# A change to a kernel

A Trainium2 kernel in raw Bass. Each change is traced through the code before it is run; then its result is given, and at the end why.

## The inputs

From the reference program:

~~~python
kernel_name = 'mk_rec_standalone_d1_rec_r8_ea7a4e'
_drawn_inputs = setup_inputs
def setup_inputs(seed: int=0):
    np.random.seed(seed)
    _w = jnp.asarray
    def _rec_inputs():
        import jax
        import jax.numpy as jnp
        _rk = jax.random.key(seed)
        r_input = -0.000520686 + 1.00062 * jax.random.normal(jax.random.fold_in(_rk, 1), (512, 64, 16), jnp.float32)
        return r_input
    r_input = _rec_inputs()
    def _L0_rec_setup():
        import jax, jax.numpy as jnp
        import numpy as np
        BATCH, FIELDS, EMBED = (256, 64, 16)
        LAYERS = [128, 128, 128]
        key = jax.random.key(seed)
        ks = jax.random.split(key, 7)
        inp = {'input': jax.random.normal(ks[0], (BATCH, FIELDS, EMBED), dtype=jnp.float32)}
        in_ch = [FIELDS * FIELDS, FIELDS * LAYERS[0], FIELDS * LAYERS[1]]
        for i, (cin, cout) in enumerate(zip(in_ch, LAYERS)):
            scale = 1.0 / np.sqrt(cin)
            inp[f'W{i}'] = jax.random.uniform(ks[1 + 2 * i], (cout, cin), jnp.float32, -scale, scale)
            inp[f'b{i}'] = jax.random.uniform(ks[2 + 2 * i], (cout,), jnp.float32, -scale, scale)
        return inp
    _L0_rec_all = _L0_rec_setup()
    _L0_rec_in = {k: v for k, v in _L0_rec_all.items() if k in ('W0', 'b0', 'W1', 'b1', 'W2', 'b2')}
    del _L0_rec_all
    return {'r_input': r_input, 'L0_rec_W0': _L0_rec_in['W0'], 'L0_rec_b0': _L0_rec_in['b0'], 'L0_rec_W1': _L0_rec_in['W1'], 'L0_rec_b1': _L0_rec_in['b1'], 'L0_rec_W2': _L0_rec_in['W2'], 'L0_rec_b2': _L0_rec_in['b2']}
def setup_inputs(seed=0):
    import zlib
    import numpy as np
    out = dict(_drawn_inputs(seed))
    spreads = {}
    factors = {}
    for name, (base, spread) in spreads.items():
        noise = np.random.default_rng([zlib.crc32(name.encode()), seed]).standard_normal(out[name].shape)
        drawn = base * np.exp(spread * noise) if base else spread * noise
        out[name] = jnp.asarray(drawn.astype(out[name].dtype))
    for name, factor in factors.items():
        out[name] = (out[name] * factor).astype(out[name].dtype)
    return out
~~~

## The kernel

This version passes the check below. Parts that the changes do not touch are left out, as marked.

~~~python
from contextlib import ExitStack
import concourse.bass as bass
from concourse import mybir
F32 = mybir.dt.float32
F32R = mybir.dt.float32r
ALU = mybir.AluOpType
ACT = mybir.ActivationFunctionType
AX = mybir.AxisListType
B, F, D = 512, 64, 16
O = 128
P = 128
L = 3
TILE_B = P // D
HALF = P // 2
HALF_B = TILE_B // 2
TILES = 4
GROUP = TILES * P
GROUP_B = TILES * TILE_B
GROUPS = B // GROUP_B
QUARTERS = 4
QG = GROUPS // QUARTERS
QB = B // QUARTERS
ZT = F // 4 + 1
ZLAST = F // 2
ZCOPIES = 3
UPPER_LOWER, LOWER_UPPER = slice(ZLAST, 2 * ZLAST), slice(2 * ZLAST, 3 * ZLAST)
ZSLOTS = 6
ZPARTS = 4
CF = 4
CHUNK = CF * O
CHUNKS = F // CF
YB = 4
HELPED = (1, 4, 6, 9, 12, 14)
HN = len(HELPED)
SUMMED = tuple(c for c in range(CHUNKS) if c not in HELPED)
SN = CF * len(SUMMED)
HSLOTS = 3
POOL_STEPS = HN + 1
X2H_AT, X2L_AT = 8, 10
LAYER2_AT = 14
OWN_AT = 11
BDL_AT = (11, 13, 15, 15)
QUARTER_PARTS = 8
QUARTER_AT = [CHUNKS + 2 + k for k in range(QUARTER_PARTS)]
LOWER_AT = 4
SUM_AT = 6
FIELDS_LOWER_AT = (9, 14)
AHEAD_AT = [9 + t * 46 // (ZT - 1) for t in range(ZT)]
PARTS_BEFORE = 5
LOWER_BEFORE = 4
TURN_AT = 30
SPLIT_AT = AHEAD_AT[-1] + 1
LOWER_AFTER = 3
W2_AT = 10
W1_LEAD = 3
W2_LOADED_AT = 13
POOL_PAIRS = 17
PRODUCTS_AT = ((2, 1, 1, 1, 1, 0), (1, 1, 1, 1, 1, 0), (1, 1, 1, 1, 1, 0), (1, 0, 0, 0, 0, 0))
def zslot(t):
    return t % ZSLOTS
def last_in(t, slots):
    return max(range(t % slots, ZT, slots))
def cin_kernel(nc, x, w0, b0, w1, b1, w2, b2, out):
    with ExitStack() as ctx:
        def sb(name, shape, dt=F32):
            return ctx.enter_context(nc.sbuf_tensor(name, shape, dt))
        def ps(name, shape):
            return ctx.enter_context(nc.psum_tensor(name, shape, F32))
        def sem(name):
            return ctx.enter_context(nc.semaphore(name))
        w1h = sb("w1h", [P, CHUNKS, CHUNK], F32R)
        w1l = sb("w1l", [P, CHUNKS, CHUNK], F32R)
        w2t = sb("w2t", [P, F, O])
        gram = sb("gram", [P, F, QB])
        w0h = sb("w0h", [P, ZT, O], F32R)
        w0l = sb("w0l", [P, ZT - 1, O], F32R)
        z = sb("z", [P, ZSLOTS, GROUP])
        zh = sb("zh", [P, ZPARTS, GROUP], F32R)
        zl = sb("zl", [P, ZPARTS, GROUP], F32R)
        xg = sb("xg", [P, GROUP])
        x1h = sb("x1h", [P, GROUP], F32R)
        x1l = sb("x1l", [P, GROUP], F32R)
        x0t = sb("x0t", [P, TILES, F])
        x0th = sb("x0th", [P, TILES, F], F32R)
        x0tl = sb("x0tl", [P, TILES, F])
        bdh = sb("bdh", [P, 2, HALF_B, F], F32R)
        bdl = sb("bdl", [P, 2, HALF_B, F], F32R)
        acc = sb("acc", [P, 2, CF, O])
        prod = sb("prod", [P, HSLOTS, CF, O])
        pacc = sb("pacc", [P, CF, O])
        x2 = sb("x2", [P, 2, O])
        x2h = sb("x2h", [P, 2, O], F32R)
        x2l = sb("x2l", [P, 2, O], F32R)
        own_r = sb("own_r", [P, TILE_B], F32R)
        ident = sb("ident", [P, P])
        own = sb("own", [P, TILE_B])
        own_half = sb("own_half", [P, HALF_B])
# ... lines 98 to 103 left out
        sums0, sums1 = sums[:, 0], sums[:, 1]
# ... lines 105 to 112 left out
        l0 = ps("l0", [P, GROUP])
        l2p = ps("l2p", [P, 2, CHUNK])
        xt = ps("xt", [P, TILES, F])
        s1 = l2p[:, 1, HALF_B * F:HALF_B * F + TILE_B]
        l2 = xt[:].rearrange("p t f -> p (t f)")[:, 0:QB]
        w0_loaded = sem("w0_loaded")
        w1_loaded = sem("w1_loaded")
# ... lines 120 to 127 left out
        wh_made = sem("wh_made")
        w2_turned = sem("w2_turned")
        w2_kept = sem("w2_kept")
        xg_loaded = sem("xg_loaded")
        b_loaded = [sem(f"b_loaded{i}") for i in range(ZSLOTS)]
        z_made = sem("z_made")
        zh_made = sem("zh_made")
        zl_made = sem("zl_made")
        z_used = sem("z_used")
        xt_made = sem("xt_made")
        x0t_made = sem("x0t_made")
        own_made = sem("own_made")
        x0tl_made = sem("x0tl_made")
        bdh_made = sem("bdh_made")
        bdl_made = sem("bdl_made")
        x2h_made = sem("x2h_made")
        x2l_made = sem("x2l_made")
        x1h_made = sem("x1h_made")
        x1l_made = sem("x1l_made")
        l0_used = sem("l0_used")
        y_made = sem("y_made")
        y_used = [sem(f"y_used{i}") for i in range(YB)]
        acc_step = sem("acc_step")
        prod_made = sem("prod_made")
        pool_step = sem("pool_step")
        x2_made = sem("x2_made")
        l2p_made = sem("l2p_made")
        l2p_used = sem("l2p_used")
# ... lines 156 to 161 left out
        W0_STEPS = -(-ZT // 4)
        def steps_before(lead):
            steps = [("w0", r, r % YB) for r in range(W0_STEPS)]
            for i in range(CHUNKS + lead):
                if i < CHUNKS:
                    steps.append(("w1", i, i % YB))
                steps += [("l0", t, None) for t in range(ZT) if t * CHUNKS // ZT == i - lead]
            return steps
        PREP, PE_PREP = steps_before(0), steps_before(W1_LEAD)
        def turned_in(steps):
            return sum(what != "l0" for what, _, _ in steps)
        def uses(steps, bank):
            return sum(b == bank for _, _, b in steps)
        def weights(of_w0, of_w1, what, r, bank):
            if what == "w1":
                return of_w1[:, r, :], y[bank][:]
            if r < W0_STEPS - 1:
                return of_w0[:, 4 * r:4 * r + 4, :], y[bank][:].rearrange("p (t o) -> p t o", o=O)
            rows = slice(0, z_rows(ZT - 1)) if of_w0 is w0h else UPPER_LOWER
            return w0h[rows, ZT - 1, :], y[bank][rows, 0:O]
        def z_rows(t):
            return P if t < ZT - 1 else ZCOPIES * ZLAST
        def tile_added(tile):
            return SN * tile + 2 * SN
        def x2_ready(tile):
            return tile + 3
        def layer2_ready(tile):
            return tile + 3
        def pool_at(tile, step):
            return POOL_STEPS * tile + (POOL_STEPS + 1 + step)
        FIRST, LAST = slice(0, TILES - 1), slice(TILES - 1, TILES)
        def columns(tiles):
            return slice(tiles.start * P, tiles.stop * P)
        def groups(engine, body):
            body(0, "first")
            with engine.Fori(1, GROUPS - 1) as n:
                body(n, "inner")
            body(GROUPS - 1, "last")
        block = ctx.enter_context(nc.Block())
        @block.sync
        def _(sp):
            def front(n, first):
                if first:
                    rows = x[0:GROUP_B]
                else:
                    rows = x[bass.ds(n * GROUP_B, GROUP_B), :, :]
                    sp.wait_ge(z_made, ZT * n)
                    sp.wait_ge(xt_made, n)
                for half in range(2):
                    sp.dma_start(xg[half * F:(half + 1) * F, :].rearrange("f (b d) -> f b d", d=D),
                                 rows.rearrange("b f d -> f b d")).then_inc(xg_loaded, 16)
                sp.wait_ge(xg_loaded, 32 * n + 32)
                for t in range(ZT):
                    if t >= ZSLOTS:
                        sp.wait_ge(zl_made, ZT * n + (t - ZSLOTS + 1))
                    elif not first:
                        sp.wait_ge(zl_made, ZT * (n - 1) + (last_in(t, ZSLOTS) + 1))
                    shift, slot = 2 * t, zslot(t)
                    if t < ZT - 1:
                        for half in range(2):
                            sp.dma_start(z[half * F:(half + 1) * F, slot, :],
                                         xg[shift + half:shift + half + F, :]).then_inc(b_loaded[slot], 16)
                    else:
                        rows = z_rows(t)
                        sp.dma_start(z[0:rows, slot, :], xg[shift:shift + rows, :]).then_inc(b_loaded[slot], 32)
            front(0, True)
            with sp.Fori(1, GROUPS) as n:
# ... lines 229 to 261 left out
            def product(n, t):
                slot, rows = zslot(t), z_rows(t)
                of_group = len(range(slot, ZT, ZSLOTS))
                pool.wait_ge(b_loaded[slot], 32 * (of_group * n + t // ZSLOTS + 1))
                nc.gpsimd.tensor_tensor(z[0:rows, slot, :], z[0:rows, slot, :], xg[0:rows, :],
                                        ALU.mult).then_inc(z_made, 1)
            def add_products(tile, h):
                pool.wait_ge(prod_made, HN * tile + (HN + h + 1))
                pool.wait_ge(pool_step, pool_at(tile, h - 1))
                if h == 1:
                    pool.wait_ge(x2_made, x2_ready(tile - 1))
                    nc.gpsimd.tensor_tensor(pacc[:], prod[:, 0], prod[:, 1], ALU.add).then_inc(pool_step, 1)
                else:
                    nc.gpsimd.tensor_tensor(pacc[:], pacc[:], prod[:, h % HSLOTS], ALU.add).then_inc(pool_step, 1)
            def combine(tile, slot):
                pool.wait_ge(acc_step, tile_added(tile))
                pool.wait_ge(pool_step, pool_at(tile, HN - 1))
                nc.gpsimd.tensor_tensor(pacc[:], pacc[:], acc[:, slot], ALU.add).then_inc(pool_step, 1)
                pool.wait_ge(pool_step, pool_at(tile, HN))
                nc.gpsimd.tensor_tensor(pacc[:, 0:2], pacc[:, 0:2], pacc[:, 2:4], ALU.add).then_inc(pool_step, 1)
                pool.wait_ge(pool_step, pool_at(tile, HN + 1))
                pool.wait_ge(l2p_made, layer2_ready(tile - 2))
                nc.gpsimd.tensor_tensor(x2[:, slot], pacc[:, 0], pacc[:, 1], ALU.add).then_inc(x2_made, 1)
# ... lines 285 to 288 left out
                    def products(step):
                        if kind != "last":
                            for _ in range(PRODUCTS_AT[j][step]):
                                product(n + 1, next(ahead))
# ... lines 293 to 305 left out
        def _(act):
            act.sem_inc(l2p_used, 1)
            act.sem_inc(l2_used, 1)
            act.sem_inc(prod_made, HN)
            def load(to, of, loaded):
                part = F * O // 8
                for k in range(8):
                    act.dma_start(to[:, k * part:(k + 1) * part], of[:, k * part:(k + 1) * part]).then_inc(loaded, 16)
            act.dma_start(w0raw, w0).then_inc(w0_loaded, 16)
            act.dma_start(b0c[:], b0.rearrange("(p a) -> p a", a=1)).then_inc(bias_loaded, 16)
            act.dma_start(b2c[:], b2.rearrange("(p a) -> p a", a=1)).then_inc(bias_loaded, 16)
            act.dma_start(b1r[:], b1.rearrange("(a o) -> a o", a=1).to_broadcast((P, O))).then_inc(bias_loaded, 16)
            load(w1raw, w1, w1_loaded)
            def upper_product(n, t):
                rows = z_rows(t)
                act.wait_ge(z_made, ZT * n + t + 1)
                if t >= ZPARTS:
                    act.wait_ge(z_used, ZT * n + (t - ZPARTS + 1))
                elif not isinstance(n, int) or n > 0:
                    act.wait_ge(z_used, ZT * (n - 1) + (last_in(t, ZPARTS) + 1))
                nc.scalar.copy(zh[0:rows, t % ZPARTS, :], z[0:rows, zslot(t), :]).then_inc(zh_made, 1)
            def fields(n, tiles, first):
                act.wait_ge(xt_made, n + 1)
                if not first:
                    act.wait_ge(acc_step, tile_added((n - 1) * TILES + (tiles.stop - 1)))
                    act.wait_ge(prod_made, HN * TILES * n - HN * TILES + HN * (tiles.stop + 1))
                    act.wait_ge(x0tl_made, 2 * n + (1 if tiles == LAST else 0) - 1)
                nc.scalar.copy(x0th[:, tiles, :], xt[:, tiles, :])
                nc.scalar.copy(x0t[:, tiles, :], xt[:, tiles, :]).then_inc(x0t_made, 1)
            def upper(n, tiles, first):
                if tiles == FIRST:
                    act.wait_ge(z_used, ZT * n + ZT)
                else:
                    act.wait_ge(x1l_made, 2 * n + 1)
                    if not first:
                        act.wait_ge(y_made, CHUNKS * TILES * n)
                nc.scalar.activation(x1h[:, columns(tiles)], l0[:, columns(tiles)], ACT.Identity,
                                     bias=b0c[:, 0:1]).then_inc(x1h_made, 1)
            def upper_x2(tile, slot):
                act.wait_ge(x2_made, x2_ready(tile))
                nc.scalar.copy(x2h[:, slot], x2[:, slot]).then_inc(x2h_made, 1)
            def lower_row(tile, n, j, b):
                if b == 0:
                    act.wait_ge(x0tl_made, 2 * n + (2 if j == TILES - 1 else 1))
                    act.wait_ge(l2p_made, layer2_ready(tile - 2))
                    act.wait_ge(own_made, 1)
                ins = nc.scalar.activation(bdl[:, j % 2, b, :], x0tl[:, j, :], ACT.Copy, scale=own_half[:, b:b + 1])
                if b == HALF_B - 1:
                    ins.then_inc(bdl_made, 1)
            def layer2_out(tile, to):
                act.wait_ge(l2p_made, layer2_ready(tile))
                nc.scalar.copy(gram[:, :, bass.ds(to, TILE_B)].rearrange("p f (k b) -> p f k b", k=2),
                               l2p[:, :, 0:HALF_B * F].rearrange("p k (b f) -> p f k b", f=F))
                nc.scalar.copy(sums1[:, bass.ds(tile * TILE_B, TILE_B)], s1).then_inc(l2p_used, 1)
            def quarter_out(q):
                act.wait_ge(l2_made, q)
                nc.scalar.activation(sums2_from_1[:, bass.ds(q * QB, QB)], l2, ACT.Identity,
                                     bias=b2d[:, 0:1]).then_inc(l2_used, 1)
            def w2_out(c):
                act.wait_ge(w2_turned, c + 1)
                nc.scalar.copy(w2t[:, CF * c:CF * c + CF, :], l2p[:, c % 2, :].rearrange("p (f o) -> p f o", o=O)) \
                    .then_inc(w2_kept, 1)
            def body(n, kind):
                act.wait_ge(x0t_made, 2 * n + 1)
                for e in range(TILES * CHUNKS):
                    j, c = divmod(e, CHUNKS)
# ... lines 372 to 376 left out
                    if e == CHUNKS * (TILES - 1):
                        act.wait_ge(x0t_made, 2 * n + 2)
                    if c in HELPED:
                        multiply(tile, j, c)
                    if kind == "first" and W2_AT <= e - 1 < W2_AT + CHUNKS:
                        w2_out(e - 1 - W2_AT)
                    if c == X2H_AT and (kind != "first" or j > 0):
                        upper_x2(tile - 1, (j - 1) % 2)
                    for b, at in enumerate(BDL_AT):
                        if at == c:
                            lower_row(tile, n, j, b)
                    if c == LAYER2_AT + 1 and (kind != "first" or j > 0):
                        before = (n * TILES + (j - 1) + QG * TILES) % (QG * TILES) if kind != "first" else j - 1
                        layer2_out(tile - 1, before * TILE_B)
                    if e == QUARTER_AT[-1] + 1 and kind == "inner":
                        with act.If_eq(act.to_reg(n % QG), 0):
                            quarter_out(n // QG)
                    if e + PARTS_BEFORE in AHEAD_AT and kind != "last":
                        upper_product(n + 1, AHEAD_AT.index(e + PARTS_BEFORE))
                    if e == SPLIT_AT and kind != "last":
                        upper(n + 1, FIRST, False)
                        fields(n + 1, FIRST, False)
            def multiply(tile, j, c):
                h = HELPED.index(c)
                act.wait_ge(y_made, CHUNKS * tile + c + 1)
                before = (h - HSLOTS) % HN
                act.wait_ge(pool_step, pool_at(tile, max(before, 1) - (POOL_STEPS if h < HSLOTS else 0)))
                for k in range(CF):
                    f = CF * c + k
                    last = nc.scalar.activation(prod[:, h % HSLOTS, k, :], y[c % YB][:, k * O:(k + 1) * O],
                                                ACT.Copy, scale=x0t[:, j, f:f + 1])
                last.then_inc(prod_made, 1)
            act.wait_ge(bias_loaded, 48)
            for k, (what, r, bank) in enumerate(PREP):
                if what == "l0":
                    upper_product(0, r)
                    continue
                if (what, r) == ("w1", W2_LOADED_AT):
                    load(w2raw, w2, w2_loaded)
                act.wait_ge(prep_made, turned_in(PREP[:k]) + 1)
                part, of = weights(w0h, w1h, what, r, bank)
                nc.scalar.copy(part, of).then_inc(wh_made, 1)
            for tiles in (FIRST, LAST):
                fields(0, tiles, True)
                upper(0, tiles, True)
            act.wait_ge(bias_made, 1)
            groups(act, body)
            upper_x2(GROUPS * TILES - 1, 1)
            layer2_out(GROUPS * TILES - 1, (QG * TILES - 1) * TILE_B)
            quarter_out(QUARTERS)
            for r in range(0, B // P, 2):
                act.wait_ge(turned, r + 1)
                nc.scalar.copy(outs[:, r, :], y[r][:, 0:L * O]).then_inc(outs_made[0], 1)
        @block.vector
        def _(dve):
            dve.sem_inc(acc_step, SN)
            dve.wait_ge(w0_loaded, 16)
            nc.vector.tensor_copy(w0pair[:, 0:F], w0raw[:, 0:F * F:F + 1])
            for r in range(W0_STEPS):
                shifts = range(max(8 * r, 1), min(8 * r + 8, POOL_PAIRS))
                if shifts:
                    pair_weights(nc.vector.tensor_tensor, shifts).then_inc(pair_made, 1)
            dve.wait_ge(bias_loaded, 48)
            nc.vector.tensor_scalar(b0d[:], b0c[:], float(D), None, ALU.mult)
            nc.vector.tensor_scalar(b2d[:], b2c[:], float(D), None, ALU.mult).then_inc(bias_made, 1)
            def lower_product(n, t):
                rows, slot = z_rows(t), t % ZPARTS
                dve.wait_ge(zh_made, ZT * n + t + 1)
                if t == ZT - 1:
                    part = zh[LOWER_UPPER, slot, :]
                    nc.vector.tensor_tensor(part, z[LOWER_UPPER, zslot(t), :], part.bitcast(F32),
                                            ALU.subtract).then_inc(zl_made, 1)
                    return
                nc.vector.tensor_tensor(zl[0:rows, slot, :], z[0:rows, zslot(t), :],
                                        zh[0:rows, slot, :].bitcast(F32), ALU.subtract).then_inc(zl_made, 1)
            def own_rows(tile, j):
                dve.wait_ge(l2p_made, layer2_ready(tile - 2))
                dve.wait_ge(own_made, 1)
                shape = [P, HALF_B, F]
                nc.vector.tensor_tensor(bdh[:, j % 2], x0th[:, j, :].bitcast(F32).unsqueeze(1).to_broadcast(shape),
                                        own_half[:].unsqueeze(2).to_broadcast(shape), ALU.mult).then_inc(bdh_made, 1)
            def lower_fields(n, tiles, first):
                dve.wait_ge(x0t_made, 2 * n + (1 if tiles == FIRST else 2))
                if not first:
                    dve.wait_ge(bdl_made, TILES * (n - 1) + tiles.stop)
                nc.vector.tensor_tensor(x0tl[:, tiles, :], x0t[:, tiles, :], x0th[:, tiles, :].bitcast(F32),
                                        ALU.subtract).then_inc(x0tl_made, 1)
            def lower_x2(tile, slot):
                dve.wait_ge(x2h_made, tile + 1)
                nc.vector.tensor_tensor(x2l[:, slot], x2[:, slot], x2h[:, slot].bitcast(F32),
                                        ALU.subtract).then_inc(x2l_made, 1)
            def lower(n, tiles):
                dve.wait_ge(x1h_made, 2 * n + (1 if tiles == FIRST else 2))
                cols = columns(tiles)
                nc.vector.scalar_tensor_tensor(out=x1l[:, cols], in0=l0[:, cols], scalar=b0c[:, 0:1],
                                               in1=x1h[:, cols].bitcast(F32), op0=ALU.add,
                                               op1=ALU.subtract).then_inc(x1l_made, 1)
            def sum_elements(n):
                to = sums0[:, bass.ds(n * GROUP_B, GROUP_B)]
                nc.vector.tensor_reduce(to, l0[:].rearrange("p (b d) -> p b d", d=D), AX.X,
                                        ALU.add).then_inc(l0_used, 1)
            def add_fields(tile, j, c):
                m = SUMMED.index(c)
                if m == 0:
                    dve.wait_ge(x2_made, x2_ready(tile - 2))
                dve.wait_ge(y_made, CHUNKS * tile + c + 1)
                for k in range(CF):
                    f = CF * c + k
                    to, of = acc[:, j % 2, k, :], y[c % YB][:, k * O:(k + 1) * O]
                    if m > 0 and k % 2 == 0:
                        dve.wait_ge(acc_step, SN * tile + (SN + CF * (m - 1) + k + 2))
                    if m == 0 and k > 0:
                        ins = nc.vector.tensor_scalar(to, of, x0t[:, j, f:f + 1], None, ALU.mult)
                    else:
                        ins = nc.vector.scalar_tensor_tensor(out=to, in0=of, scalar=x0t[:, j, f:f + 1],
                                                             in1=b1r[:] if m == 0 else to,
                                                             op0=ALU.mult, op1=ALU.add)
                    ins.then_inc(acc_step, 1)
            def body(n, kind):
                dve.wait_ge(x0t_made, 2 * n + 1)
                for e in range(TILES * CHUNKS):
# ... lines 498 to 502 left out
                    if e == CHUNKS * (TILES - 1):
                        dve.wait_ge(x0t_made, 2 * n + 2)
                    if c in SUMMED:
                        add_fields(n * TILES + j, j, c)
                    if e == FIELDS_LOWER_AT[0]:
                        lower_fields(n, FIRST, kind == "first")
                    if e == FIELDS_LOWER_AT[1]:
                        lower_fields(n, LAST, kind == "first")
                    if c == X2L_AT and (kind != "first" or j > 0):
                        lower_x2(n * TILES + (j - 1), (j - 1) % 2)
                    if c == OWN_AT:
                        own_rows(n * TILES + j, j)
                    if e + LOWER_BEFORE in AHEAD_AT and kind != "last":
                        lower_product(n + 1, AHEAD_AT.index(e + LOWER_BEFORE))
                    if e == SPLIT_AT + LOWER_AFTER and kind != "last":
                        lower(n + 1, FIRST)
            dve.wait_ge(consts_made, 1)
            nc.vector.tensor_copy(own_r[:], own[:])
            nc.vector.tensor_tensor(own_half[:], own[:, 0:HALF_B], own[:, HALF_B:TILE_B], ALU.add).then_inc(own_made, 1)
            for k, (what, r, bank) in enumerate(PREP):
                if what == "l0":
                    lower_product(0, r)
                    continue
                dve.wait_ge(wh_made, turned_in(PREP[:k]) + 1)
                part, of = weights(w0l, w1l, what, r, bank)
                whole, _ = weights(w0h, w1h, what, r, bank)
                if (what, r) == ("w0", W0_STEPS - 1):
                    whole = part
                nc.vector.tensor_tensor(part, of, whole.bitcast(F32), ALU.subtract).then_inc(y_used[bank], 1)
            lower(0, FIRST)
            lower(0, LAST)
            sum_elements(0)
            groups(dve, body)
            lower_x2(GROUPS * TILES - 1, 1)
            dve.wait_ge(l0_used, GROUPS)
            nc.vector.tensor_scalar(sums0, sums0, b0d[:, 0:1], None, ALU.add).then_inc(sums_made, 1)
            for r in range(1, B // P, 2):
                dve.wait_ge(turned, r + 1)
                nc.vector.tensor_copy(outs[:, r, :], y[r][:, 0:L * O]).then_inc(outs_made[1], 1)
        @block.tensor
        def _(pe):
            pe.sem_inc(l2p_made, 2)
            def by_parts(to, xh, xl, wh, wl, first, last, x_stationary):
                for k, (a, b) in enumerate(((xh, wh), (xh, wl), (xl, wh))):
                    stationary, moving = (a, b) if x_stationary else (b, a)
                    ins = nc.tensor.matmul(to, stationary, moving, start=(first and k == 0), stop=(last and k == 2))
                return ins
            def layer0(n, t):
                rows, slot = z_rows(t), t % ZPARTS
                pe.wait_ge(zl_made, ZT * n + t + 1)
                if t == ZT - 1:
                    nc.tensor.matmul(l0[:], w0h[0:rows, t, :], zh[0:rows, slot, :], start=False,
                                     stop=True).then_inc(z_used, 1)
                    return
                by_parts(l0[:], zh[0:rows, slot, :], zl[0:rows, slot, :], w0h[0:rows, t, :], w0l[0:rows, t, :],
                         t == 0, False, False).then_inc(z_used, 1)
            def turn_fields():
                for j in range(TILES):
                    last = nc.tensor.transpose(xt[:, j, :], xg[0:F, j * P:(j + 1) * P], ident[0:F, 0:F])
                last.then_inc(xt_made, 1)
            def turn_w2(c):
                if c >= 2:
                    pe.wait_ge(w2_kept, c - 1)
                for k in range(CF):
                    last = nc.tensor.transpose(l2p[:, c % 2, k * O:(k + 1) * O],
                                               w2raw.rearrange("o (h f) -> o f h", f=F)[:, CF * c + k, :], ident[:])
                last.then_inc(w2_turned, 1)
            def quarter(q, part, fields_kept):
                if part == 0:
                    pe.wait_ge(l2p_used, q * (QG * TILES) + 1)
                    pe.wait_ge(x0t_made, fields_kept)
                each = F // QUARTER_PARTS
                for f in range(part * each, (part + 1) * each):
                    last = nc.tensor.matmul(l2, w2t[:, f, :], gram[:, f, :], start=(f == 0), stop=(f == F - 1))
                if part == QUARTER_PARTS - 1:
                    last.then_inc(l2_made, 1)
            def layer2(tile, slot):
                pe.wait_ge(x2l_made, tile + 1)
                pe.wait_ge(bdh_made, tile + 1)
                pe.wait_ge(bdl_made, tile + 1)
                pe.wait_ge(l2p_used, tile + 1)
                for k in range(2):
                    half = slice(k * HALF, (k + 1) * HALF)
                    by_parts(l2p[:, k, 0:HALF_B * F], x2h[half, slot], x2l[half, slot],
                             bdh[half, slot].rearrange("p b f -> p (b f)"),
                             bdl[half, slot].rearrange("p b f -> p (b f)"), True, True, True)
                nc.tensor.matmul(s1, x2h[:, slot], own_r[:], start=True, stop=False)
                nc.tensor.matmul(s1, x2l[:, slot], own_r[:], start=False, stop=True).then_inc(l2p_made, 1)
            def chunk(tile, j, c):
                before, late = (c - YB) % CHUNKS, c < YB
                if before in HELPED:
                    value = HN * tile + (HN + HELPED.index(before) + 1) - (HN if late else 0)
                    pe.wait_ge(prod_made, value)
                else:
                    value = SN * tile + (SN + CF * SUMMED.index(before) + CF) - (SN if late else 0)
                    pe.wait_ge(acc_step, value)
                cols = slice(j * P, (j + 1) * P)
                by_parts(y[c % YB][:], x1h[:, cols], x1l[:, cols], w1h[:, c, :], w1l[:, c, :],
                         True, True, True).then_inc(y_made, 1)
# ... lines 602 to 668 left out
_INS = ["r_input", "L0_rec_W0", "L0_rec_b0", "L0_rec_W1", "L0_rec_b1", "L0_rec_W2", "L0_rec_b2"]
_OUTS = [((B, L * O), "float32")]
def kernel(**inputs):
# ... lines 672 to 677 left out
    for name in _INS:
        a = _np.ascontiguousarray(inputs[name])
        arrays[f"in_{name}_dram"] = a
        args.append(nc.dram_tensor(f"in_{name}_dram", a.shape, _mybir.dt.from_np(a.dtype), kind="ExternalInput").ap())
    for i, (shape, dtype) in enumerate(_OUTS):
        dt = _mybir.dt.from_np(_np.dtype(dtype))
        args.append(nc.dram_tensor(f"out_{i}_dram", shape, dt, kind="ExternalOutput").ap())
# ... lines 685 to 689 left out
~~~

## The check

Each version is built for the chip and then run in the instruction-level simulator with its race detector on. The run must end, and the outputs must be finite and agree with the reference within bounds. A version can fail by a data race, a semaphore race, a deadlock, NaN or inf, wrong values, a read of memory that it has not written, or a refusal by the build. The simulator fills memory that was never written with NaN and refuses most reads of bytes that still belong to an earlier tile.

## Change 1, to the kernel above

~~~diff
--- before.py
+++ after.py
@@ -24,30 +24,27 @@
 ZLAST = F // 2
 ZCOPIES = 3
 UPPER_LOWER, LOWER_UPPER = slice(ZLAST, 2 * ZLAST), slice(2 * ZLAST, 3 * ZLAST)
-ZSLOTS = 6
-ZPARTS = 4
+ZSLOTS = 9
 CF = 4
 CHUNK = CF * O
 CHUNKS = F // CF
 YB = 4
-HELPED = (1, 4, 6, 9, 12, 14)
+HELPED = (1, 4, 7, 10, 13)
 HN = len(HELPED)
 SUMMED = tuple(c for c in range(CHUNKS) if c not in HELPED)
 SN = CF * len(SUMMED)
 HSLOTS = 3
 POOL_STEPS = HN + 1
-X2H_AT, X2L_AT = 8, 10
-LAYER2_AT = 14
+LAYER2_AT = 12
 OWN_AT = 11
-BDL_AT = (11, 13, 15, 15)
+GRAM = HALF_B * F
 QUARTER_PARTS = 8
 QUARTER_AT = [CHUNKS + 2 + k for k in range(QUARTER_PARTS)]
 LOWER_AT = 4
 SUM_AT = 6
-FIELDS_LOWER_AT = (9, 14)
 AHEAD_AT = [9 + t * 46 // (ZT - 1) for t in range(ZT)]
-PARTS_BEFORE = 5
-LOWER_BEFORE = 4
+LEFT_PARTS_AT = AHEAD_AT[-1] - 5
+LEFT_LOWER_AT = AHEAD_AT[-1] - 4
 TURN_AT = 30
 SPLIT_AT = AHEAD_AT[-1] + 1
 LOWER_AFTER = 3
@@ -55,7 +52,7 @@
 W1_LEAD = 3
 W2_LOADED_AT = 13
 POOL_PAIRS = 17
-PRODUCTS_AT = ((2, 1, 1, 1, 1, 0), (1, 1, 1, 1, 1, 0), (1, 1, 1, 1, 1, 0), (1, 0, 0, 0, 0, 0))
+PRODUCTS_AT = ((2, 1, 1, 1, 1), (1, 1, 1, 1, 1), (1, 1, 1, 1, 0), (2, 0, 0, 0, 0))
 def zslot(t):
     return t % ZSLOTS
 def last_in(t, slots):
@@ -72,26 +69,19 @@
         w1l = sb("w1l", [P, CHUNKS, CHUNK], F32R)
         w2t = sb("w2t", [P, F, O])
         gram = sb("gram", [P, F, QB])
-        w0h = sb("w0h", [P, ZT, O], F32R)
-        w0l = sb("w0l", [P, ZT - 1, O], F32R)
+        w0t = sb("w0t", [P, ZT - 1, O])
+        w0left = sb("w0left", [P, O], F32R)
         z = sb("z", [P, ZSLOTS, GROUP])
-        zh = sb("zh", [P, ZPARTS, GROUP], F32R)
-        zl = sb("zl", [P, ZPARTS, GROUP], F32R)
+        zleft = sb("zleft", [P, GROUP], F32R)
         xg = sb("xg", [P, GROUP])
         x1h = sb("x1h", [P, GROUP], F32R)
         x1l = sb("x1l", [P, GROUP], F32R)
         x0t = sb("x0t", [P, TILES, F])
-        x0th = sb("x0th", [P, TILES, F], F32R)
-        x0tl = sb("x0tl", [P, TILES, F])
-        bdh = sb("bdh", [P, 2, HALF_B, F], F32R)
-        bdl = sb("bdl", [P, 2, HALF_B, F], F32R)
+        bd = sb("bd", [P, 2, GRAM + HALF_B])
         acc = sb("acc", [P, 2, CF, O])
         prod = sb("prod", [P, HSLOTS, CF, O])
         pacc = sb("pacc", [P, CF, O])
         x2 = sb("x2", [P, 2, O])
-        x2h = sb("x2h", [P, 2, O], F32R)
-        x2l = sb("x2l", [P, 2, O], F32R)
-        own_r = sb("own_r", [P, TILE_B], F32R)
         ident = sb("ident", [P, P])
         own = sb("own", [P, TILE_B])
         own_half = sb("own_half", [P, HALF_B])
@@ -113,7 +103,6 @@
         l0 = ps("l0", [P, GROUP])
         l2p = ps("l2p", [P, 2, CHUNK])
         xt = ps("xt", [P, TILES, F])
-        s1 = l2p[:, 1, HALF_B * F:HALF_B * F + TILE_B]
         l2 = xt[:].rearrange("p t f -> p (t f)")[:, 0:QB]
         w0_loaded = sem("w0_loaded")
         w1_loaded = sem("w1_loaded")
@@ -131,17 +120,13 @@
         xg_loaded = sem("xg_loaded")
         b_loaded = [sem(f"b_loaded{i}") for i in range(ZSLOTS)]
         z_made = sem("z_made")
-        zh_made = sem("zh_made")
-        zl_made = sem("zl_made")
+        left_made = sem("left_made")
+        left_lowered = sem("left_lowered")
         z_used = sem("z_used")
         xt_made = sem("xt_made")
         x0t_made = sem("x0t_made")
         own_made = sem("own_made")
-        x0tl_made = sem("x0tl_made")
-        bdh_made = sem("bdh_made")
-        bdl_made = sem("bdl_made")
-        x2h_made = sem("x2h_made")
-        x2l_made = sem("x2l_made")
+        bd_made = sem("bd_made")
         x1h_made = sem("x1h_made")
         x1l_made = sem("x1l_made")
         l0_used = sem("l0_used")
@@ -170,15 +155,16 @@
         PREP, PE_PREP = steps_before(0), steps_before(W1_LEAD)
         def turned_in(steps):
             return sum(what != "l0" for what, _, _ in steps)
+        def parted(what, r):
+            return what == "w1" or (what, r) == ("w0", W0_STEPS - 1)
+        def parted_in(steps):
+            return sum(parted(what, r) for what, r, _ in steps)
         def uses(steps, bank):
             return sum(b == bank for _, _, b in steps)
-        def weights(of_w0, of_w1, what, r, bank):
+        def weights(of_w1, what, r, bank, rows):
             if what == "w1":
                 return of_w1[:, r, :], y[bank][:]
-            if r < W0_STEPS - 1:
-                return of_w0[:, 4 * r:4 * r + 4, :], y[bank][:].rearrange("p (t o) -> p t o", o=O)
-            rows = slice(0, z_rows(ZT - 1)) if of_w0 is w0h else UPPER_LOWER
-            return w0h[rows, ZT - 1, :], y[bank][rows, 0:O]
+            return w0left[rows, :], y[bank][rows, 0:O]
         def z_rows(t):
             return P if t < ZT - 1 else ZCOPIES * ZLAST
         def tile_added(tile):
@@ -213,9 +199,9 @@
                 sp.wait_ge(xg_loaded, 32 * n + 32)
                 for t in range(ZT):
                     if t >= ZSLOTS:
-                        sp.wait_ge(zl_made, ZT * n + (t - ZSLOTS + 1))
+                        sp.wait_ge(z_used, ZT * n + (t - ZSLOTS + 1))
                     elif not first:
-                        sp.wait_ge(zl_made, ZT * (n - 1) + (last_in(t, ZSLOTS) + 1))
+                        sp.wait_ge(z_used, ZT * (n - 1) + (last_in(t, ZSLOTS) + 1))
                     shift, slot = 2 * t, zslot(t)
                     if t < ZT - 1:
                         for half in range(2):
@@ -316,21 +302,19 @@
             act.dma_start(b2c[:], b2.rearrange("(p a) -> p a", a=1)).then_inc(bias_loaded, 16)
             act.dma_start(b1r[:], b1.rearrange("(a o) -> a o", a=1).to_broadcast((P, O))).then_inc(bias_loaded, 16)
             load(w1raw, w1, w1_loaded)
-            def upper_product(n, t):
-                rows = z_rows(t)
+            def left_parts(n):
+                t = ZT - 1
+                rows = slice(0, z_rows(t))
                 act.wait_ge(z_made, ZT * n + t + 1)
-                if t >= ZPARTS:
-                    act.wait_ge(z_used, ZT * n + (t - ZPARTS + 1))
-                elif not isinstance(n, int) or n > 0:
-                    act.wait_ge(z_used, ZT * (n - 1) + (last_in(t, ZPARTS) + 1))
-                nc.scalar.copy(zh[0:rows, t % ZPARTS, :], z[0:rows, zslot(t), :]).then_inc(zh_made, 1)
+                if not isinstance(n, int) or n > 0:
+                    act.wait_ge(z_used, ZT * n)
+                nc.scalar.copy(zleft[rows, :], z[rows, zslot(t), :]).then_inc(left_made, 1)
             def fields(n, tiles, first):
                 act.wait_ge(xt_made, n + 1)
                 if not first:
                     act.wait_ge(acc_step, tile_added((n - 1) * TILES + (tiles.stop - 1)))
                     act.wait_ge(prod_made, HN * TILES * n - HN * TILES + HN * (tiles.stop + 1))
-                    act.wait_ge(x0tl_made, 2 * n + (1 if tiles == LAST else 0) - 1)
-                nc.scalar.copy(x0th[:, tiles, :], xt[:, tiles, :])
+                    act.wait_ge(bd_made, TILES * n - TILES + tiles.stop)
                 nc.scalar.copy(x0t[:, tiles, :], xt[:, tiles, :]).then_inc(x0t_made, 1)
             def upper(n, tiles, first):
                 if tiles == FIRST:
@@ -341,22 +325,12 @@
                         act.wait_ge(y_made, CHUNKS * TILES * n)
                 nc.scalar.activation(x1h[:, columns(tiles)], l0[:, columns(tiles)], ACT.Identity,
                                      bias=b0c[:, 0:1]).then_inc(x1h_made, 1)
-            def upper_x2(tile, slot):
-                act.wait_ge(x2_made, x2_ready(tile))
-                nc.scalar.copy(x2h[:, slot], x2[:, slot]).then_inc(x2h_made, 1)
-            def lower_row(tile, n, j, b):
-                if b == 0:
-                    act.wait_ge(x0tl_made, 2 * n + (2 if j == TILES - 1 else 1))
-                    act.wait_ge(l2p_made, layer2_ready(tile - 2))
-                    act.wait_ge(own_made, 1)
-                ins = nc.scalar.activation(bdl[:, j % 2, b, :], x0tl[:, j, :], ACT.Copy, scale=own_half[:, b:b + 1])
-                if b == HALF_B - 1:
-                    ins.then_inc(bdl_made, 1)
             def layer2_out(tile, to):
                 act.wait_ge(l2p_made, layer2_ready(tile))
                 nc.scalar.copy(gram[:, :, bass.ds(to, TILE_B)].rearrange("p f (k b) -> p f k b", k=2),
-                               l2p[:, :, 0:HALF_B * F].rearrange("p k (b f) -> p f k b", f=F))
-                nc.scalar.copy(sums1[:, bass.ds(tile * TILE_B, TILE_B)], s1).then_inc(l2p_used, 1)
+                               l2p[:, :, 0:GRAM].rearrange("p k (b f) -> p f k b", f=F))
+                nc.scalar.copy(sums1[:, bass.ds(tile * TILE_B, TILE_B)].rearrange("p (k b) -> p k b", k=2),
+                               l2p[:, :, GRAM:GRAM + HALF_B]).then_inc(l2p_used, 1)
             def quarter_out(q):
                 act.wait_ge(l2_made, q)
                 nc.scalar.activation(sums2_from_1[:, bass.ds(q * QB, QB)], l2, ACT.Identity,
@@ -380,19 +354,14 @@
                         multiply(tile, j, c)
                     if kind == "first" and W2_AT <= e - 1 < W2_AT + CHUNKS:
                         w2_out(e - 1 - W2_AT)
-                    if c == X2H_AT and (kind != "first" or j > 0):
-                        upper_x2(tile - 1, (j - 1) % 2)
-                    for b, at in enumerate(BDL_AT):
-                        if at == c:
-                            lower_row(tile, n, j, b)
                     if c == LAYER2_AT + 1 and (kind != "first" or j > 0):
                         before = (n * TILES + (j - 1) + QG * TILES) % (QG * TILES) if kind != "first" else j - 1
                         layer2_out(tile - 1, before * TILE_B)
                     if e == QUARTER_AT[-1] + 1 and kind == "inner":
                         with act.If_eq(act.to_reg(n % QG), 0):
                             quarter_out(n // QG)
-                    if e + PARTS_BEFORE in AHEAD_AT and kind != "last":
-                        upper_product(n + 1, AHEAD_AT.index(e + PARTS_BEFORE))
+                    if e == LEFT_PARTS_AT and kind != "last":
+                        left_parts(n + 1)
                     if e == SPLIT_AT and kind != "last":
                         upper(n + 1, FIRST, False)
                         fields(n + 1, FIRST, False)
@@ -409,19 +378,23 @@
             act.wait_ge(bias_loaded, 48)
             for k, (what, r, bank) in enumerate(PREP):
                 if what == "l0":
-                    upper_product(0, r)
+                    if r == ZT - 1:
+                        left_parts(0)
                     continue
                 if (what, r) == ("w1", W2_LOADED_AT):
                     load(w2raw, w2, w2_loaded)
                 act.wait_ge(prep_made, turned_in(PREP[:k]) + 1)
-                part, of = weights(w0h, w1h, what, r, bank)
+                if not parted(what, r):
+                    nc.scalar.copy(w0t[:, 4 * r:4 * r + 4, :],
+                                   y[bank][:].rearrange("p (t o) -> p t o", o=O)).then_inc(y_used[bank], 1)
+                    continue
+                part, of = weights(w1h, what, r, bank, slice(0, z_rows(ZT - 1)))
                 nc.scalar.copy(part, of).then_inc(wh_made, 1)
             for tiles in (FIRST, LAST):
                 fields(0, tiles, True)
                 upper(0, tiles, True)
             act.wait_ge(bias_made, 1)
             groups(act, body)
-            upper_x2(GROUPS * TILES - 1, 1)
             layer2_out(GROUPS * TILES - 1, (QG * TILES - 1) * TILE_B)
             quarter_out(QUARTERS)
             for r in range(0, B // P, 2):
@@ -439,32 +412,18 @@
             dve.wait_ge(bias_loaded, 48)
             nc.vector.tensor_scalar(b0d[:], b0c[:], float(D), None, ALU.mult)
             nc.vector.tensor_scalar(b2d[:], b2c[:], float(D), None, ALU.mult).then_inc(bias_made, 1)
-            def lower_product(n, t):
-                rows, slot = z_rows(t), t % ZPARTS
-                dve.wait_ge(zh_made, ZT * n + t + 1)
-                if t == ZT - 1:
-                    part = zh[LOWER_UPPER, slot, :]
-                    nc.vector.tensor_tensor(part, z[LOWER_UPPER, zslot(t), :], part.bitcast(F32),
-                                            ALU.subtract).then_inc(zl_made, 1)
-                    return
-                nc.vector.tensor_tensor(zl[0:rows, slot, :], z[0:rows, zslot(t), :],
-                                        zh[0:rows, slot, :].bitcast(F32), ALU.subtract).then_inc(zl_made, 1)
+            def left_lower(n):
+                dve.wait_ge(left_made, n + 1)
+                part = zleft[LOWER_UPPER, :]
+                nc.vector.tensor_tensor(part, z[LOWER_UPPER, zslot(ZT - 1), :], part.bitcast(F32),
+                                        ALU.subtract).then_inc(left_lowered, 1)
             def own_rows(tile, j):
                 dve.wait_ge(l2p_made, layer2_ready(tile - 2))
                 dve.wait_ge(own_made, 1)
                 shape = [P, HALF_B, F]
-                nc.vector.tensor_tensor(bdh[:, j % 2], x0th[:, j, :].bitcast(F32).unsqueeze(1).to_broadcast(shape),
-                                        own_half[:].unsqueeze(2).to_broadcast(shape), ALU.mult).then_inc(bdh_made, 1)
-            def lower_fields(n, tiles, first):
-                dve.wait_ge(x0t_made, 2 * n + (1 if tiles == FIRST else 2))
-                if not first:
-                    dve.wait_ge(bdl_made, TILES * (n - 1) + tiles.stop)
-                nc.vector.tensor_tensor(x0tl[:, tiles, :], x0t[:, tiles, :], x0th[:, tiles, :].bitcast(F32),
-                                        ALU.subtract).then_inc(x0tl_made, 1)
-            def lower_x2(tile, slot):
-                dve.wait_ge(x2h_made, tile + 1)
-                nc.vector.tensor_tensor(x2l[:, slot], x2[:, slot], x2h[:, slot].bitcast(F32),
-                                        ALU.subtract).then_inc(x2l_made, 1)
+                nc.vector.tensor_tensor(bd[:, j % 2, 0:GRAM].rearrange("p (b f) -> p b f", f=F),
+                                        x0t[:, j, :].unsqueeze(1).to_broadcast(shape),
+                                        own_half[:].unsqueeze(2).to_broadcast(shape), ALU.mult).then_inc(bd_made, 1)
             def lower(n, tiles):
                 dve.wait_ge(x1h_made, 2 * n + (1 if tiles == FIRST else 2))
                 cols = columns(tiles)
@@ -504,36 +463,31 @@
                         dve.wait_ge(x0t_made, 2 * n + 2)
                     if c in SUMMED:
                         add_fields(n * TILES + j, j, c)
-                    if e == FIELDS_LOWER_AT[0]:
-                        lower_fields(n, FIRST, kind == "first")
-                    if e == FIELDS_LOWER_AT[1]:
-                        lower_fields(n, LAST, kind == "first")
-                    if c == X2L_AT and (kind != "first" or j > 0):
-                        lower_x2(n * TILES + (j - 1), (j - 1) % 2)
                     if c == OWN_AT:
                         own_rows(n * TILES + j, j)
-                    if e + LOWER_BEFORE in AHEAD_AT and kind != "last":
-                        lower_product(n + 1, AHEAD_AT.index(e + LOWER_BEFORE))
+                    if e == LEFT_LOWER_AT and kind != "last":
+                        left_lower(n + 1)
                     if e == SPLIT_AT + LOWER_AFTER and kind != "last":
                         lower(n + 1, FIRST)
             dve.wait_ge(consts_made, 1)
-            nc.vector.tensor_copy(own_r[:], own[:])
+            for slot in range(2):
+                nc.vector.tensor_tensor(bd[:, slot, GRAM:GRAM + HALF_B], own[:, 0:HALF_B], own[:, HALF_B:TILE_B], ALU.add)
             nc.vector.tensor_tensor(own_half[:], own[:, 0:HALF_B], own[:, HALF_B:TILE_B], ALU.add).then_inc(own_made, 1)
             for k, (what, r, bank) in enumerate(PREP):
                 if what == "l0":
-                    lower_product(0, r)
+                    if r == ZT - 1:
+                        left_lower(0)
                     continue
-                dve.wait_ge(wh_made, turned_in(PREP[:k]) + 1)
-                part, of = weights(w0l, w1l, what, r, bank)
-                whole, _ = weights(w0h, w1h, what, r, bank)
-                if (what, r) == ("w0", W0_STEPS - 1):
-                    whole = part
+                if not parted(what, r):
+                    continue
+                dve.wait_ge(wh_made, parted_in(PREP[:k]) + 1)
+                part, of = weights(w1l, what, r, bank, UPPER_LOWER)
+                whole, _ = weights(w1h, what, r, bank, UPPER_LOWER)
                 nc.vector.tensor_tensor(part, of, whole.bitcast(F32), ALU.subtract).then_inc(y_used[bank], 1)
             lower(0, FIRST)
             lower(0, LAST)
             sum_elements(0)
             groups(dve, body)
-            lower_x2(GROUPS * TILES - 1, 1)
             dve.wait_ge(l0_used, GROUPS)
             nc.vector.tensor_scalar(sums0, sums0, b0d[:, 0:1], None, ALU.add).then_inc(sums_made, 1)
             for r in range(1, B // P, 2):
@@ -548,14 +502,14 @@
                     ins = nc.tensor.matmul(to, stationary, moving, start=(first and k == 0), stop=(last and k == 2))
                 return ins
             def layer0(n, t):
-                rows, slot = z_rows(t), t % ZPARTS
-                pe.wait_ge(zl_made, ZT * n + t + 1)
+                rows, slot = z_rows(t), zslot(t)
                 if t == ZT - 1:
-                    nc.tensor.matmul(l0[:], w0h[0:rows, t, :], zh[0:rows, slot, :], start=False,
+                    pe.wait_ge(left_lowered, n + 1)
+                    nc.tensor.matmul(l0[:], w0left[0:rows, :], zleft[0:rows, :], start=False,
                                      stop=True).then_inc(z_used, 1)
                     return
-                by_parts(l0[:], zh[0:rows, slot, :], zl[0:rows, slot, :], w0h[0:rows, t, :], w0l[0:rows, t, :],
-                         t == 0, False, False).then_inc(z_used, 1)
+                pe.wait_ge(z_made, ZT * n + t + 1)
+                nc.tensor.matmul(l0[:], w0t[:, t, :], z[:, slot, :], start=(t == 0), stop=False).then_inc(z_used, 1)
             def turn_fields():
                 for j in range(TILES):
                     last = nc.tensor.transpose(xt[:, j, :], xg[0:F, j * P:(j + 1) * P], ident[0:F, 0:F])
@@ -577,17 +531,14 @@
                 if part == QUARTER_PARTS - 1:
                     last.then_inc(l2_made, 1)
             def layer2(tile, slot):
-                pe.wait_ge(x2l_made, tile + 1)
-                pe.wait_ge(bdh_made, tile + 1)
-                pe.wait_ge(bdl_made, tile + 1)
+                pe.wait_ge(x2_made, x2_ready(tile))
+                pe.wait_ge(bd_made, tile + 1)
                 pe.wait_ge(l2p_used, tile + 1)
                 for k in range(2):
                     half = slice(k * HALF, (k + 1) * HALF)
-                    by_parts(l2p[:, k, 0:HALF_B * F], x2h[half, slot], x2l[half, slot],
-                             bdh[half, slot].rearrange("p b f -> p (b f)"),
-                             bdl[half, slot].rearrange("p b f -> p (b f)"), True, True, True)
-                nc.tensor.matmul(s1, x2h[:, slot], own_r[:], start=True, stop=False)
-                nc.tensor.matmul(s1, x2l[:, slot], own_r[:], start=False, stop=True).then_inc(l2p_made, 1)
+                    last = nc.tensor.matmul(l2p[:, k, 0:GRAM + HALF_B], x2[half, slot], bd[half, slot, :],
+                                            start=True, stop=True)
+                last.then_inc(l2p_made, 1)
             def chunk(tile, j, c):
                 before, late = (c - YB) % CHUNKS, c < YB
                 if before in HELPED:
~~~

### Trace

1. The diff, in order.
- Constants: ZSLOTS 6→9, ZPARTS gone, HELPED (1,4,7,10,13) so HN=5, SUMMED has 11 entries, SN=44, POOL_STEPS=6; LAYER2_AT 14→12; GRAM=256; LEFT_PARTS_AT=50, LEFT_LOWER_AT=51; PRODUCTS_AT has rows of 5.
- Buffers: w0t, w0left, zleft, bd replace w0h/w0l, zh/zl, x0th/x0tl, bdh/bdl, x2h/x2l, own_r; PSUM view s1 goes.
- Semaphores: left_made, left_lowered, bd_made replace eight others.
- parted/parted_in and a new weights; SP waits z_used instead of zl_made.
- ACT: left_parts, fields, layer2_out, prep copies; upper_x2 and lower_row go.
- DVE: left_lower, own_rows into bd, bd constant columns, prep; lower_fields and lower_x2 go.
- PE: layer0, except at t=16, and layer2 take fp32 operands.
- HSLOTS=3 and `multiply` stay as they were.

2. Space. Removed per partition: w0h 8704, w0l 8192, zh and zl 16384, and the smaller ones. Added: w0t 8192, w0left 512, three z slots 6144, zleft 2048, bd 2080. The total shrinks.

3. z slots. t=16 has slot 7. Its load waits z_used ≥ 17n+8, so layer0 of t=7 has finished. The next group's t=7 waits 17(n-1)+last_in(7,9)+1 = 17(n-1)+17. That z_used increment follows left_lowered, hence the ACT and DVE reads too. Slot 8 has last_in 8 and of_group 1, and `32 * (of_group * n + t // ZSLOTS + 1)` matches 32 per load. Closed.

4. Left part. ACT writes zleft rows 0:96, DVE replaces rows 64:96 with the remainder, and w0left rows 32:64 get the weights' remainder. The three copies give high×high, high×low, low×high. Reuse of zleft is held by `act.wait_ge(z_used, ZT * n)`. Sound.

5. Does layer0(0,t) still wait for w0t? It waits only on z_made, while ACT now writes w0t and increments y_used. W0_STEPS=5 uses banks 0,1,2,3,0, and PE_PREP puts l0 t=0 after w1 step 3, by which point every bank has been reused. The PE prep loop is left out, so its y_used waits are not visible. ACT and DVE increments of one y_used are separated by prep_made and wh_made, and parted_in counts exactly the steps that increment wh_made. No fault shows.

6. layer2. Operands are x2[half, slot] and bd[half, slot, :], fp32, 260 columns into one bank per k. Columns 256:260 of both bd slots are written by DVE before any own_rows, and bd_made follows them. own_half on rows 0:64 selects batches 0–3 and on rows 64:128 batches 4–7, which matches `(k b)` in sums1. The x2 rewrite in combine waits l2p_made ≥ tile+1, which is layer2(tile-2). bd has the same wait in own_rows. The removed parts need no wait elsewhere.

7. layer2(0) moves from e=30 to e=28, while ACT's w2_out(15) reads l2p at e=26. The printed waits, l2p_used ≥ 1 included, do not order this. The PE body is left out; nothing is concluded.

8. Products. Row sums are 6+5+4+2=17. t=15 and t=16 go to step 0 of tile 3, and PE needs them at e=52 and e=55, ACT needs t=16 at e=50. Exact placement in the pool body is left out. t=16 was in tile 3's step 0 with ACT at e=50 before as well, and h=1 stays at c=4, so its position relative to that add is unchanged. No cycle follows.

9. The prod ring with HN=5. Slot is h%3, so h=0..4 use 0,1,2,0,1. Pool reads slot 0 for h=3 in `pacc[:], prod[:, h % HSLOTS]`, and slot 1 for h=4. Who last held slot 0 when the next tile's h=0 writes it? h=3 of the tile before. `before = (h - HSLOTS) % HN` gives (0-3)%5 = 2. With HN=6 it gave 3, the right holder; 6 is a multiple of HSLOTS and 5 is not.

10. Values: for tile 1, h=0, ACT waits pool_at(1, 2-6) = 6+7-4 = 9 = pool_at(0,2). That is add h=2 of tile 0. Add h=3, value 10, reads prod[:,0] and may still be pending. For h=1, before=3: the wait is 10, but slot 1's reader is add h=4, value 11. For h=2, before=4 is stricter than its holder, h=2. Within a tile, h=3 waits add 1 and h=4 waits add 1, both right.

11. Does another wait on ACT's path cover add h=3 of tile 0 before e=17? `act.wait_ge(y_made, CHUNKS * tile + c + 1)` leads to PE chunk(1,c=1), which waits prod_made for h=4 of tile 0. That is an ACT increment, and its own multiply waited only for add h=1. layer2_out at c=13 reaches combine(tile-2) only. upper_x2 waited for x2_made, but sat at c=8 and is now gone.

12. PE now waits z_made from the same Pool queue, so could that cover it? By e=17 PE has reached at most layer0 t=3, whose product belongs to step 2 of tile 0, not past add h=3. In the last group there are no products at all, so z_made adds nothing there, yet tiles 1 to 3 repeat the reuse. DVE's x2_made wait is for tile-2. The Trainium skill's overview says the engines are independent processors ordered only by semaphores, so ACT's write to prod[:,0] and Pool's read of it are unordered.

13. Could the ring give wrong numbers first? Pool usually reads slot 0 several chunks before e=17, so values may well be right. The missing order exists regardless of timing.

14. Weighing: z, zleft, bd and layer2 hold as printed; steps 5, 7 and 8 rest partly on unseen lines. The prod ring lacks an order on every schedule from tile 1 on. The forecast is a data race between ACT's multiply and Pool's add_products on prod.

Verdict before the run: it fails with a data race (chance of passing: 6 in 100).

### Result

The version failed with a data race.

~~~text
RaceCondition: Single-core race (core 0)
WRITE(prod) without proper synchronization with prior op READ(prod) which is Pool instruction #68, but this WRITE is only synchronized with Pool instructions through #66.
Prior Instruction I-315 :  PL TensorTensor wait:S[pool_step]>=9 out=[dt.float32@pacc_set:[[512, 128], [1, 512]]] in=[dt.float32@pacc_set:[[512, 128], [1, 512]], dt.float32@prod_set:[[1536, 128], [1, 512]]] op=AluOpType.add  update:S[pool_step]++1
Current Instruction I-899 : ACT Activation wait:S[pool_step]>=9 out=[dt.float32@prod_set:[[1536, 128], [1, 128]]] in=[dt.float32@y1_set:[[512, 128], [1, 128]], 0, dt.float32@x0t_set+68:[[256, 128], [1, 1]], 0] func=ActivationFunctionType.Copy 
~~~

## Trying a fix

Steps 9 and 10 found it. I-315 is Pool's tile 0 add h=3, reading prod slot 0 under pool_step>=9; I-899 is ACT's tile 1 h=0 write (x0t offset 68 = 64 + 4), also waiting for 9. Ten is needed, and 11 for h=1.

~~~diff
--- before.py
+++ after.py
@@ -369,5 +369,5 @@
                 h = HELPED.index(c)
                 act.wait_ge(y_made, CHUNKS * tile + c + 1)
-                before = (h - HSLOTS) % HN
+                before = h - HSLOTS if h >= HSLOTS else max(range(h, HN, HSLOTS))
                 act.wait_ge(pool_step, pool_at(tile, max(before, 1) - (POOL_STEPS if h < HSLOTS else 0)))
                 for k in range(CF):
~~~

For h=0, 1, 2 the holder becomes h=3, 4, 2 of the tile before, giving 10, 11, 9 for tile 1; h=3 and h=4 still wait for add 1. Tile 0's values stay at most 5, below the initial 7. The awaited adds need only products ACT has already made, so no cycle appears in the printed code. The l2p hand-over of step 7 lies later and could still surface from left-out lines; that is the main risk. Chance of passing: 80 in 100.

The patched version passed the check.

The pass confirms that `prod` is no longer overwritten unordered; the patched version was not run on a chip. It cures the fault and keeps the change, giving up only slack for h=0 and h=1. No other printed place needs mending. "Tile 0's values stay at most 5" holds for h=0 to 2: h=3 and h=4 wait for 8. "need only products" is false: `add_products` waits for `x2_made` at h=1. The l2p risk guessed at left-out lines.

## Why change 1 failed

The rewrite of a ring slot must be ordered after another engine's last read of the slot, by the writer's own wait or through other waits; here nothing but the wait in `multiply` could do it. `(h - HSLOTS) % HN` names that reader for every h < HSLOTS when HN is a multiple of HSLOTS, which protected these lines while HN was 6. The rule comes from the code; the Trainium skill's overview adds that engines synchronize only through semaphores. A chip has the same open order, so a late Pool add could take the next tile's products (not run).

The trace in hindsight. The forecast before the run was right; steps 9 and 10 decided it, and steps 11 and 12 rightly ruled out other cover.

Step 1 is false in "replace eight others": seven semaphores go, zh_made, zl_made, x0tl_made, bdh_made, bdl_made, x2h_made and x2l_made. Nothing hangs on it.

Steps 5, 7 and 8 rested partly on left-out lines. The patched version keeps those parts and passes, which settles the doubts for the check only. Step 13's "Pool usually reads slot 0 several chunks before e=17" is an estimate that no run tested. The patched version orders the second instance, h=1, too, but no run tested that one alone.

To carry over. When a change alters how many items per round pass through a ring, recompute by hand, for each item of the next round, which item last held its slot: a modulo by the item count names it only for suitable counts, such as multiples of the ring size.
